# A change to a kernel

A Trainium2 kernel in raw Bass. Each change is traced through the code before it is run; then its result is given, and at the end why.

## The inputs

The reference program's inputs, by name, type and shape:

~~~text
L0_attn_x: float32 [4, 2048, 256]
L0_attn_Wq: float32 [256, 256]
L0_attn_Wk: float32 [256, 256]
L0_attn_Wv: float32 [256, 256]
L0_attn_Wo: float32 [256, 256]
L0_attn_bo: float32 [256]
L0_ffn_w1: float32 [8, 256, 128]
L0_ffn_b1: float32 [8, 128]
L0_ffn_w2: float32 [8, 128, 256]
L0_ffn_b2: float32 [8, 256]
L0_ffn_centroids: float32 [8, 256]
L0_ffn_w_route: float32 [8, 256]
~~~

## The kernel

This version passes the check below. Parts that the changes do not touch are left out, as marked.

~~~python
from contextlib import ExitStack
import concourse.bass as bass
from concourse import mybir
F32 = mybir.dt.float32
BF16 = mybir.dt.bfloat16
F32R = mybir.dt.float32r
I32 = mybir.dt.int32
ALU = mybir.AluOpType
ACT = mybir.ActivationFunctionType
AX = mybir.AxisListType
P = 128
B, N, D = 4, 2048, 256
H, HD = 16, 16
E, F = 8, 128
CH = 512
NC = N // CH
NCH = B * NC
TT = CH // P
KD = D // P
# ... lines 20 to 25 left out
PRODUCTS = ((0, 0), (0, 1), (1, 0))
LEAD = 2
def done(n):
    return n + 1 + LEAD
def two_before(n):
    return n - 1 + LEAD
def wait_alone(eng, semaphore, value, passed):
    eng.wait_ge(semaphore, value)
    eng.sem_inc(passed, 1)
def layer_kernel(nc, x, wqkv, wo, bo, w1, b1, w2, b2, cent, wr, cos, sin, tri, ident, out):
    ctx = ExitStack()
    with ctx:
        def sb(name, shape, dt=F32):
            return ctx.enter_context(nc.sbuf_tensor(name, shape, dt))
        def sem(name):
            return ctx.enter_context(nc.semaphore(name))
# ... lines 42 to 44 left out
        bank = ctx.enter_context(nc.psum_tensor("bank", [P, 8, CH], F32))
        ident_sb = sb("ident_sb", [P, P])
# ... lines 47 to 53 left out
def load_const(nc, ctx, sb, sem, ident, ident_sb):
    loaded = sem("ident_loaded")
    with nc.Block() as block:
        @block.sync
        def _(sp):
            sp.dma_start(ident_sb[:], ident).then_inc(loaded, 16)
            sp.wait_ge(loaded, 16)
def project(nc, ctx, x, wqkv, cos, sin, ident_sb, bank, parts_dram, v_dram):
    def sb(name, shape, dt=F32):
        return ctx.enter_context(nc.sbuf_tensor(name, shape, dt))
    def sem(name):
        return ctx.enter_context(nc.semaphore(name))
    NT = 2 * KD
    w_in = sb("a_w_in", [P, KD, 3 * D])
    w = [sb(f"a_w{i}", [P, KD, 3 * D], F32R) for i in range(2)]
    cos_sb = sb("cos_sb", [P, N])
    sin_sb = sb("sin_sb", [P, N])
    x_sb = [sb(f"a_x{u}", [P, TT, D]) for u in range(2)]
    xn = [sb(f"a_xn{u}", [P, TT, D]) for u in range(2)]
    xnT = [[sb(f"a_xnT{u}{i}", [P, KD, CH], F32R) for i in range(2)] for u in range(2)]
    stats = sb("a_stats", [P, TT, 6])
# ... lines 75 to 80 stand in the diff
    rot = [sb(f"a_rot{u}", [P, NT, CH]) for u in range(2)]
    rest = sb("a_rest", [P, NT, CH])
    parts = [sb(f"a_parts{u}", [P, 3, NT, CH], BF16) for u in range(2)]
    v_sb = [sb(f"a_v{u}", [P, TT, H, 2 * HD]) for u in range(2)]
    passed = sem("a_passed")
    weights_loaded = sem("a_weights_loaded")
    x_loaded = [sem(f"a_x_loaded{u}") for u in range(2)]
    parts_stored = [sem(f"a_parts_stored{u}") for u in range(2)]
    v_stored = [sem(f"a_v_stored{u}") for u in range(2)]
    consts_set = sem("a_consts_set")
# ... lines 91 to 96 stand in the diff
    xnT_ready = sem("a_xnT_ready")
    w_high_ready = sem("a_w_high_ready")
    w_ready = sem("a_w_ready")
# ... lines 100 to 119 stand in the diff
    with nc.Block() as block:
        @block.sync
        def _(sp):
            def load_x(n, u):
                sp.dma_start(x_sb[u][:], x[bass.ds(n * CH, CH), :].rearrange("(t p) d -> p t d", p=P))\
                  .then_inc(x_loaded[u], 16)
            load_x(0, 0)
            sp.dma_start(w_in[:], wqkv.rearrange("(k p) n -> p k n", p=P)).then_inc(weights_loaded, 16)
# ... lines 128 to 136 stand in the diff
                for t in range(TT):
                    sp.dma_start(v_dram[bass.ds(b, 1), :, :, c * TT + t, :].rearrange("o p g r -> p (o g) r"),
                                 v_sb[u][:, t].rearrange("p (g j) r -> p g (j r)", g=NG)).then_inc(v_stored[u], 16)
                wait_alone(sp, part2_ready, done(n) * 2, passed)
                for i in range(3):
                    for q in range(2):
                        sp.dma_start(parts_dram[i, q, bass.ds(b, 1), :, c * CH:(c + 1) * CH]
                                     .rearrange("o (k p) t -> p (o k) t", p=P),
                                     parts[u][:, i, KD * q:KD * (q + 1)]).then_inc(parts_stored[u], 16)
            over_chunks(body)(sp)
            for u in range(2):
                sp.wait_ge(v_stored[u], 16 * TT * (NCH // 2 + 1))
                sp.wait_ge(parts_stored[u], 16 * 6 * (NCH // 2 + 1))
        @block.tensor
        def _(pe):
            def transposes(n, u):
                pe.wait_ge(xn_ready, done(n))
                pe.wait_ge(xnT_ready, done(n) - 1)
                for k in range(KD):
                    for t in range(TT):
                        mm = pe.transpose(bank[:, k, t * P:(t + 1) * P], xn[u][:, t, k * P:(k + 1) * P], ident_sb[:])
                mm.then_inc(xnT_summed, 1)
# ... lines 159 to 177 stand in the diff
                    for k in range(KD):
                        for i, (a, z) in enumerate(PRODUCTS):
                            mm = pe.matmul(bank[:, 6 + t // 2, (t % 2) * D:(t % 2 + 1) * D],
                                           xnT[u][a][:, k, t * P:(t + 1) * P], w[z][:, k, 2 * D:3 * D],
                                           start=(k + i == 0), stop=(k == KD - 1 and i == 2))
                mm.then_inc(v_summed, 1)
            over_chunks(body)(pe)
# ... lines 185 to 224 stand in the diff
        @block.gpsimd
# ... lines 226 to 231 stand in the diff
                pool.sem_inc(v_stored[u], 16 * TT)
            def rests(n, u, q):
                of = slice(KD * q, KD * (q + 1))
                pool.wait_ge(part0_ready, n * 2 + q + 1)
                nc.gpsimd.tensor_tensor(rest[:, of], rot[u][:, of], parts[u][:, 0, of],
                                        ALU.subtract).then_inc(rest_ready, 1)
            def last_part(n, u, q):
                of = slice(KD * q, KD * (q + 1))
# ... lines 240 to 260 stand in the diff
                ins.then_inc(ln_step, 1)
                wait_alone(dve, ln_step, n * LN_STEPS + 1, passed)
# ... lines 263 to 282 stand in the diff
                nc.vector.stream_shuffle(swapped[q][:], bank[:, 2 + KD * q:2 + KD * (q + 1), :],
# ... lines 284 to 304 stand in the diff
        return ctx.enter_context(nc.sbuf_tensor(name, shape, dt))
    def sem(name):
        return ctx.enter_context(nc.semaphore(name))
# ... lines 308 to 316 left out
    passed = sem("b_passed")
# ... lines 318 to 342 left out
            def load(b, g, u):
                for to, picked, q in ((q_sb, QPART, 0), (k_sb, KPART, 1)):
                    for r, part in enumerate(picked):
                        sp.dma_start(to[u][r * HD:(r + 1) * HD, :, :],
                                     parts_dram[part, q, bass.ds(b, 1), g * JH * HD:(g + 1) * JH * HD, :]
                                     .rearrange("o (j d) t -> d (o j) t", d=HD)).then_inc(qkv_loaded[u], 16)
                sp.dma_start(v_sb[u][:].rearrange("p k j r -> p (k j r)"),
                             v_dram[bass.ds(b, 1), :, g].rearrange("o p k r -> (o p) (k r)")).then_inc(qkv_loaded[u], 16)
# ... lines 351 to 455 left out
def experts(nc, ctx, x, wo, bo, w1, b1, w2, b2, cent, wr, ident_sb, bank, att_dram, out):
    def sb(name, shape, dt=F32):
        return ctx.enter_context(nc.sbuf_tensor(name, shape, dt))
    def sem(name):
        return ctx.enter_context(nc.semaphore(name))
    wo_in = sb("c_wo_in", [P, KD, D])
    w1_in = sb("c_w1_in", [P, KD, E, F])
    w2_in = sb("c_w2_in", [P, E, D])
    wo_sb = [sb(f"c_wo{i}", [P, KD, D], F32R) for i in range(2)]
    bo_sb = sb("c_bo", [P, TT, D])
    w1_sb = [sb(f"c_w1{i}", [P, KD, E, F], F32R) for i in range(2)]
    b1_sb = sb("c_b1", [P, E])
    w2_sb = [sb(f"c_w2{i}", [P, E, D], F32R) for i in range(2)]
    b2_sb = sb("c_b2", [E, D])
# ... lines 470 to 475 left out
    minus_half = sb("c_minus_half", [P, TT])
# ... lines 477 to 479 left out
    x_sb = [sb(f"c_x{u}", [P, TT, D]) for u in range(2)]
    x2 = [sb(f"c_x2{u}", [P, TT, D]) for u in range(2)]
    xn = [sb(f"c_xn{u}", [P, TT, D]) for u in range(2)]
    xnT32 = [sb(f"c_xnT32{u}", [P, KD, CH]) for u in range(2)]
    xnT = [[sb(f"c_xnT{u}{i}", [P, KD, CH], F32R) for i in range(2)] for u in range(2)]
    scoresT = sb("c_scoresT", [P, P])
    stats = sb("c_stats", [P, TT, 6])
    mv = sb("c_mv", [P, TT, 2])
    var_eps = sb("c_var_eps", [P, TT])
    rstd = sb("c_rstd", [P, TT])
    sq = sb("c_sq", [P, TT])
    root = sb("c_root", [P, TT])
    length = [sb(f"c_length{u}", [P, TT]) for u in range(2)]
# ... lines 493 to 499 left out
    gates = [sb(f"c_gates{u}", [P, TT, E]) for u in range(2)]
    gatesT = sb("c_gatesT", [E, CH])
    HB = 4
    hid32 = [sb(f"c_hid32{i}", [P, CH]) for i in range(HB)]
    hid = [sb(f"c_hid{i}", [P, E, CH], F32R) for i in range(2)]
    acc = [sb(f"c_acc{u}", [P, TT, D]) for u in range(2)]
    y = [sb(f"c_y{u}", [P, TT, D]) for u in range(2)]
    passed = sem("c_passed")
    weights_loaded = sem("c_weights_loaded")
    att_loaded = [sem(f"c_att_loaded{u}") for u in range(2)]
    out_stored = [sem(f"c_out_stored{u}") for u in range(2)]
    consts_set = sem("c_consts_set")
    cent_step = sem("c_cent_step")
    cent_rooted = sem("c_cent_rooted")
# ... lines 514 to 519 stand in the diff
    rstd_ready = sem("c_rstd_ready")
    xn_ready = sem("c_xn_ready")
    xnT_summed = sem("c_xnT_summed")
    xnT_high_ready = sem("c_xnT_high_ready")
    xnT_ready = sem("c_xnT_ready")
    weights_high = sem("c_weights_high")
    weights_ready = sem("c_weights_ready")
    att_high = sem("c_att_high")
    att_ready = sem("c_att_ready")
    scoresT_summed = sem("c_scoresT_summed")
    scoresT_ready = sem("c_scoresT_ready")
    hid32_ready = sem("c_hid32_ready")
    hid_high = sem("c_hid_high")
    scores_summed = sem("c_scores_summed")
    gate_step = sem("c_gate_step")
    exps_ready = sem("c_exps_ready")
    gates_ready = sem("c_gates_ready")
    gatesT_summed = sem("c_gatesT_summed")
    gatesT_ready = sem("c_gatesT_ready")
    hid_summed = sem("c_hid_summed")
    hid_ready = sem("c_hid_ready")
# ... lines 541 to 556 stand in the diff
            def load(n, u):
                sp.dma_start(att_sb[u][:], att_dram[bass.ds(n, 1)].rearrange("o (k p) t -> p (o k) t", p=P))\
                  .then_inc(att_loaded[u], 16)
                sp.dma_start(x_sb[u][:], x[bass.ds(n * CH, CH), :].rearrange("(t p) d -> p t d", p=P))\
                  .then_inc(att_loaded[u], 16)
            weights = [(cent_sb[:], cent), (wr_sb[:], wr), (wo_in[:], wo.rearrange("(k p) n -> p k n", p=P)),
                       (w1_in[:, 0], w1[:, 0:P, :].rearrange("e p f -> p e f")),
# ... lines 564 to 590 stand in the diff
                            mm = pe.matmul(bank[:, 2 + t // 2, (t % 2) * D:(t % 2 + 1) * D],
                                           att[u][a][:, k, t * P:(t + 1) * P], wo_sb[z][:, k, :],
                                           start=(k + i == 0), stop=(k == KD - 1 and i == 2))
                mm.then_inc(o_summed, 1)
            def turned(n, u):
                pe.wait_ge(xn_ready, done(n))
                pe.wait_ge(xnT_ready, done(n) - 1)
                for k in range(KD):
                    for t in range(TT):
                        mm = pe.transpose(bank[:, 4 + k, t * P:(t + 1) * P], xn[u][:, t, k * P:(k + 1) * P], ident_sb[:])
                mm.then_inc(xnT_summed, 1)
            def routed(n, u):
                pe.wait_ge(xnT_ready, done(n))
                for k in range(KD):
                    for t in range(TT):
                        mm = pe.matmul(bank[32 * t:32 * (t + 1), 2, 0:P], route[:, k, :],
                                       xnT32[u][:, k, t * P:(t + 1) * P], start=(k == 0), stop=(k == KD - 1))
                mm.then_inc(scoresT_summed, 1)
# ... lines 609 to 714 stand in the diff
            nc.gpsimd.memset(minus_half[:], -0.5).then_inc(consts_set, 1)
            nc.gpsimd.memset(half[:], 0.5).then_inc(consts_set, 1)
            pool.wait_ge(consts_set, 2)
            pool.wait_ge(cent_step, 2)
# ... lines 719 to 749 stand in the diff
            for u in range(2):
                dve.sem_inc(out_stored[u], 16)
            dve.wait_ge(weights_loaded, 16 * WEIGHTS)
# ... lines 753 to 758 stand in the diff
            nc.vector.reciprocal(cent_n[:], cent_s[:]).then_inc(cent_step, 1)
            dve.wait_ge(cent_step, 3)
            nc.vector.tensor_scalar(cent_sb[:], cent_sb[:], cent_n[:, 0:1], None, ALU.mult).then_inc(cent_step, 1)
            dve.wait_ge(routeT_summed, 1)
# ... lines 763 to 802 stand in the diff
                if stage == 4:
                    wait_alone(dve, gate_step, n * GATE_STAGES + stage, passed)
                elif stage > 0:
                    dve.wait_ge(gate_step, n * GATE_STAGES + stage)
                if stage == 0:
                    dve.wait_ge(xn_ready, done(n))
                    link(nc.vector.tensor_scalar(length[u][:], length[u][:], 1e-12, None, ALU.max))
                if stage == 1:
                    link(nc.vector.reciprocal(length[u][:], length[u][:]))
                if stage == 2:
# ... lines 813 to 836 left out
                if stage == 10:
                    nc.vector.tensor_tensor(gates[u][:], kept[:], total[:].unsqueeze(2).to_broadcast([P, TT, E]),
                                            ALU.mult).then_inc(gates_ready, 1)
            def add(n, i, u, m):
                e, a = m // 2, m % 2
                dve.wait_ge(y_summed, n * YB + m + 1)
                if m >= 2:
                    dve.wait_ge(y_added, n * YB + m - 1 + LEAD * YB)
                if e < E:
                    for t in (2 * a, 2 * a + 1):
                        ins = nc.vector.scalar_tensor_tensor(
                            out=acc[u][:, t], in0=bank[:, 6 + m % 2, (t % 2) * D:(t % 2 + 1) * D],
                            scalar=gates[u][:, t, e:e + 1], in1=(x2 if e == 0 else acc)[u][:, t],
                            op0=ALU.mult, op1=ALU.add)
                else:
                    if a == 0:
                        dve.wait_ge(out_stored[u], 16 * (i + 1))
                    ins = nc.vector.tensor_tensor(y[u][:, 2 * a:2 * a + 2],
# ... lines 855 to 874 stand in the diff
    import concourse.bacc as bacc
    from concourse.bass_utils import run_bass_kernel_spmd
# ... lines 877 to 899 left out
~~~

## The check

Each version is built for the chip and then run in the instruction-level simulator with its race detector on. The run must end, and the outputs must be finite and agree with the reference within bounds. A version can fail by a data race, a semaphore race, a deadlock, NaN or inf, wrong values, a read of memory that it has not written, or a refusal by the build. The simulator fills memory that was never written with NaN and refuses most reads of bytes that still belong to an earlier tile.

## Change 1, to the kernel above

~~~diff
--- before.py
+++ after.py
@@ -75,6 +75,7 @@
     mv = sb("a_mv", [P, TT, 2])
     std = sb("a_std", [P, TT, 1])
     rstd = sb("a_rstd", [P, TT, 1])
+    shift = sb("a_shift", [P, TT, 1])
     eps = sb("a_eps", [P, 1])
     cosed = [sb(f"a_cosed{q}", [P, KD, CH]) for q in range(2)]
     swapped = [sb(f"a_swapped{q}", [P, KD, CH]) for q in range(2)]
@@ -91,6 +92,8 @@
     ln_step = sem("a_ln_step")
     var_ready = sem("a_var_ready")
     std_ready = sem("a_std_ready")
+    shift_ready = sem("a_shift_ready")
+    halves_ready = sem("a_halves_ready")
     xn_ready = sem("a_xn_ready")
     xnT_summed = sem("a_xnT_summed")
     xnT_high_ready = sem("a_xnT_high_ready")
@@ -100,20 +103,21 @@
     qk_summed = sem("a_qk_summed")
     v_summed = sem("a_v_summed")
     v_ready = sem("a_v_ready")
+    q_step = sem("a_q_step")
     rope_step = sem("a_rope_step")
-    rot_ready = sem("a_rot_ready")
+    rot_ready = [sem("a_q_rot_ready"), sem("a_k_rot_ready")]
     part0_ready = sem("a_part0_ready")
     rest_ready = sem("a_rest_ready")
     part1_ready = sem("a_part1_ready")
     part2_ready = sem("a_part2_ready")
-    LN_STEPS, ROPE_STEPS = 2, 3 * 2
+    LN_STEPS, ROPE_STEPS = 2, 2 + 2
     def over_chunks(body):
         def run(eng):
             with eng.Fori(0, B - 1) as b:
                 for c in range(NC):
-                    body(eng, b, c, False)
+                    body(eng, b, c, NC)
             for c in range(NC):
-                body(eng, B - 1, c, c == NC - 1)
+                body(eng, B - 1, c, NC - 1 - c)
         return run
     def halves(b, c):
         return b * (NC // 2) + c // 2 + 1
@@ -128,9 +132,9 @@
             sp.dma_start(cos_sb[:], cos).then_inc(weights_loaded, 16)
             sp.dma_start(sin_sb[:], sin).then_inc(weights_loaded, 16)
             load_x(1, 1)
-            def body(sp, b, c, last):
+            def body(sp, b, c, ahead):
                 n, u = b * NC + c, c % 2
-                if not (isinstance(n, int) and n + 2 >= NCH):
+                if ahead >= 2:
                     wait_alone(sp, xn_ready, done(n), passed)
                     load_x(n + 2, u)
                 wait_alone(sp, v_ready, done(n), passed)
@@ -159,19 +163,21 @@
             pe.sem_inc(xnT_summed, LEAD)
             transposes(0, 0)
             pe.wait_ge(w_ready, 1)
-            def body(pe, b, c, last):
+            def body(pe, b, c, ahead):
                 n, u = b * NC + c, c % 2
                 pe.wait_ge(xnT_ready, done(n))
                 for t in range(NT):
-                    if t % KD == 0:
-                        pe.wait_ge(rot_ready, n * 2 + t // KD + 1)
+                    if t == 0:
+                        pe.wait_ge(rot_ready[0], n + 1)
+                    if t == KD:
+                        pe.wait_ge(halves_ready, n + 1)
                     for k in range(KD):
                         for i, (a, z) in enumerate(PRODUCTS):
                             mm = pe.matmul(bank[:, 2 + t, :], w[a][:, k, t * P:(t + 1) * P], xnT[u][z][:, k, :],
                                            start=(k + i == 0), stop=(k == KD - 1 and i == 2))
                     if t % KD == KD - 1:
                         mm.then_inc(qk_summed, 1)
-                if not last:
+                if ahead >= 1:
                     transposes(n + 1, 1 - u)
                 pe.wait_ge(v_ready, done(n) - 1)
                 for t in range(TT):
@@ -185,40 +191,52 @@
         @block.scalar
         def _(act):
             act.sem_inc(v_ready, LEAD)
+            act.sem_inc(xn_ready, LEAD)
             act.wait_ge(weights_loaded, 48)
             nc.scalar.copy(w[0][:], w_in[:]).then_inc(w_high_ready, 1)
             def spread(n):
                 act.wait_ge(var_ready, n + 1)
                 nc.scalar.activation(std[:], mv[:, :, 1:2], ACT.Sqrt, bias=eps[:, 0:1]).then_inc(std_ready, 1)
+            def normed(n, u):
+                act.wait_ge(shift_ready, n + 1)
+                act.wait_ge(xnT_summed, two_before(n))
+                for t in range(TT):
+                    ins = nc.scalar.activation(xn[u][:, t], x_sb[u][:, t], ACT.Identity, bias=shift[:, t],
+                                               scale=rstd[:, t])
+                ins.then_inc(xn_ready, 1)
             def turned(n, u):
                 act.wait_ge(xnT_summed, done(n))
                 nc.scalar.copy(xnT[u][0][:], bank[:, 0:KD, :]).then_inc(xnT_high_ready, 1)
             def part(i, n, u, q):
                 of = slice(KD * q, KD * (q + 1))
                 if i == 0:
-                    act.wait_ge(rot_ready, (n + 1) * 2 + q + 1)
+                    act.wait_ge(rot_ready[q], n + 2)
                     nc.scalar.copy(parts[u][:, 0, of], rot[u][:, of]).then_inc(part0_ready, 1)
                 else:
                     act.wait_ge(rest_ready, n * 2 + q + 1)
                     nc.scalar.copy(parts[u][:, 1, of], rest[:, of]).then_inc(part1_ready, 1)
             act.wait_ge(consts_set, 3)
             spread(0)
+            normed(0, 0)
+            spread(1)
             turned(0, 0)
-            def body(act, b, c, last):
+            def body(act, b, c, ahead):
                 n, u = b * NC + c, c % 2
-                if not last:
-                    spread(n + 1)
+                if ahead >= 1:
+                    normed(n + 1, 1 - u)
                 act.wait_ge(parts_stored[u], 16 * 6 * halves(b, c))
                 part(0, n, u, 0)
-                if not last:
+                if ahead >= 1:
                     turned(n + 1, 1 - u)
+                if ahead >= 2:
+                    spread(n + 2)
+                part(1, n, u, 0)
                 act.wait_ge(v_summed, n + 1)
                 act.wait_ge(v_stored[u], 16 * TT * halves(b, c))
                 for a in range(2):
                     ins = nc.scalar.copy(v_sb[u][:, 2 * a:2 * a + 2, :, 0:HD],
                                          bank[:, 6 + a, :].rearrange("p (t h d) -> p t h d", t=2, h=H))
                 ins.then_inc(v_ready, 1)
-                part(1, n, u, 0)
                 part(0, n, u, 1)
                 part(1, n, u, 1)
             over_chunks(body)(act)
@@ -226,6 +244,7 @@
         def _(pool):
             nc.gpsimd.memset(eps[:], 1e-5).then_inc(consts_set, 1)
             pool.sem_inc(part2_ready, LEAD * 2)
+            pool.sem_inc(rot_ready[1], 1)
             for u in range(2):
                 nc.gpsimd.memset(v_sb[u][:, :, :, HD:2 * HD], 1.0).then_inc(consts_set, 1)
                 pool.sem_inc(parts_stored[u], 16 * 6)
@@ -240,21 +259,21 @@
                 pool.wait_ge(part1_ready, n * 2 + q + 1)
                 nc.gpsimd.tensor_tensor(parts[u][:, 2, of], rest[:, of], parts[u][:, 1, of],
                                         ALU.subtract).then_inc(part2_ready, 1)
-            def body(pool, b, c, last):
+            def body(pool, b, c, ahead):
                 n, u = b * NC + c, c % 2
                 rests(n, u, 0)
                 last_part(n, u, 0)
+                pool.wait_ge(halves_ready, n + 2)
+                nc.gpsimd.tensor_tensor(rot[u][:, KD:], cosed[1][:], swapped[1][:], ALU.add).then_inc(rot_ready[1], 1)
                 rests(n, u, 1)
                 last_part(n, u, 1)
             over_chunks(body)(pool)
         @block.vector
         def _(dve):
-            dve.sem_inc(xn_ready, LEAD)
-            dve.sem_inc(rot_ready, 2)
+            dve.sem_inc(rot_ready[0], 1)
+            dve.sem_inc(halves_ready, 1)
             dve.sem_inc(xnT_ready, LEAD)
-            dve.wait_ge(w_high_ready, 1)
-            nc.vector.tensor_tensor(w[1][:], w_in[:], w[0][:].bitcast(F32), ALU.subtract).then_inc(w_ready, 1)
-            def norm(n, loads, u):
+            def statistics(n, loads, u):
                 dve.wait_ge(x_loaded[u], 16 * loads)
                 for t in range(TT):
                     ins = nc.vector.bn_stats(stats[:, t], x_sb[u][:, t])
@@ -263,20 +282,18 @@
                 for t in range(TT):
                     ins = nc.vector.bn_aggr(mv[:, t], stats[:, t])
                 ins.then_inc(var_ready, 1)
+            def factors(n):
                 dve.wait_ge(std_ready, n + 1)
+                dve.wait_ge(xn_ready, done(n) - 1)
                 nc.vector.reciprocal(rstd[:], std[:]).then_inc(ln_step, 1)
                 dve.wait_ge(ln_step, n * LN_STEPS + 2)
-                dve.wait_ge(xnT_summed, two_before(n))
-                for t in range(TT):
-                    ins = nc.vector.tensor_scalar(xn[u][:, t], x_sb[u][:, t], mv[:, t, 0:1], rstd[:, t],
-                                                  ALU.subtract, ALU.mult)
-                ins.then_inc(xn_ready, 1)
+                nc.vector.scalar_tensor_tensor(out=shift[:], in0=mv[:, :, 0:1], scalar=-1.0, in1=rstd[:],
+                                               op0=ALU.mult, op1=ALU.mult).then_inc(shift_ready, 1)
             def lows(n, u):
                 dve.wait_ge(xnT_high_ready, n + 1)
                 nc.vector.tensor_tensor(xnT[u][1][:], bank[:, 0:KD, :], xnT[u][0][:].bitcast(F32),
                                         ALU.subtract).then_inc(xnT_ready, 1)
             def rotate(n, u, c, q):
-                of = slice(KD * q, KD * (q + 1))
                 def table(of_angles):
                     return of_angles[:, c * CH:(c + 1) * CH].unsqueeze(1).to_broadcast([P, KD, CH])
                 wait_alone(dve, qk_summed, n * 2 + q + 1, passed)
@@ -284,21 +301,33 @@
                                          [i ^ 1 for i in range(32)]).then_inc(rope_step, 1)
                 nc.vector.tensor_tensor(cosed[q][:], bank[:, 2 + KD * q:2 + KD * (q + 1), :], table(cos_sb),
                                         ALU.mult).then_inc(rope_step, 1)
-                dve.wait_ge(rope_step, n * ROPE_STEPS + 3 * q + 1)
-                nc.vector.tensor_tensor(swapped[q][:], swapped[q][:], table(sin_sb), ALU.mult).then_inc(rope_step, 1)
-                dve.wait_ge(rope_step, n * ROPE_STEPS + 3 * q + 3)
-                nc.vector.tensor_tensor(rot[u][:, of], cosed[q][:], swapped[q][:], ALU.add).then_inc(rot_ready, 1)
-            norm(0, 1, 0)
+                dve.wait_ge(rope_step, n * ROPE_STEPS + 2 * q + 1)
+                ins = nc.vector.tensor_tensor(swapped[q][:], swapped[q][:], table(sin_sb), ALU.mult)
+                if q == 1:
+                    ins.then_inc(halves_ready, 1)
+                    return
+                ins.then_inc(q_step, 1)
+                dve.wait_ge(q_step, n + 1)
+                nc.vector.tensor_tensor(rot[u][:, 0:KD], cosed[0][:], swapped[0][:], ALU.add).then_inc(rot_ready[0], 1)
+            statistics(0, 1, 0)
+            factors(0)
+            dve.wait_ge(w_high_ready, 1)
+            nc.vector.tensor_tensor(w[1][:], w_in[:], w[0][:].bitcast(F32), ALU.subtract).then_inc(w_ready, 1)
+            statistics(1, 1, 1)
+            factors(1)
             lows(0, 0)
-            def body(dve, b, c, last):
+            def body(dve, b, c, ahead):
                 n, u = b * NC + c, c % 2
-                if not last:
-                    norm(n + 1, halves(b, c + 1), 1 - u)
                 dve.wait_ge(part2_ready, two_before(n) * 2)
                 rotate(n, u, c, 0)
-                if not last:
+                if ahead >= 2:
+                    statistics(n + 2, halves(b, c) + 1, u)
+                if ahead >= 1:
                     lows(n + 1, 1 - u)
+                dve.wait_ge(rot_ready[1], n + 1)
                 rotate(n, u, c, 1)
+                if ahead >= 2:
+                    factors(n + 2)
             over_chunks(body)(dve)
 def attend(nc, ctx, tri, bank, parts_dram, v_dram, att_dram):
     def sb(name, shape, dt=F32):
@@ -514,6 +543,7 @@
     routeT_summed = sem("c_routeT_summed")
     route_ready = sem("c_route_ready")
     o_summed = sem("c_o_summed")
+    x_added = sem("c_x_added")
     x2_ready = sem("c_x2_ready")
     ln_step = sem("c_ln_step")
     var_ready = sem("c_var_ready")
@@ -541,16 +571,17 @@
     y_summed = sem("c_y_summed")
     y_added = sem("c_y_added")
     YB = (E + 1) * TT // 2
+    LN_STEPS = 2
     GATE_STAGES = 10
     WEIGHTS = 8 + TT
     with nc.Block() as block:
-        def over_chunks(body):
+        def over_chunks(body, apart=1):
             def run(eng):
-                with eng.Fori(0, NCH // 2 - 1) as i:
-                    body(eng, i, 0, False)
-                    body(eng, i, 1, False)
-                body(eng, NCH // 2 - 1, 0, False)
-                body(eng, NCH // 2 - 1, 1, True)
+                with eng.Fori(0, NCH // 2 - apart) as i:
+                    for u in range(2):
+                        body(eng, i, u, 2 * i + u, 2 * apart)
+                for n in range(NCH - 2 * apart, NCH):
+                    body(eng, n // 2, n % 2, n, NCH - 1 - n)
             return run
         @block.sync
         def _(sp):
@@ -564,27 +595,28 @@
                        (w1_in[:, 1], w1[:, P:D, :].rearrange("e p f -> p e f")), (b1_sb[:], b1),
                        (w2_in[:], w2.rearrange("e f d -> f e d")), (b2_sb[:], b2)]
             weights += [(bo_sb[:, t], bo.partition_broadcast(P)) for t in range(TT)]
+            load(0, 0)
             for k, (to, source) in enumerate(weights):
                 sp.dma_start(to, source).then_inc(weights_loaded, 16)
-            load(0, 0)
             load(1, 1)
-            def body(sp, i, u, last):
-                n = 2 * i + u
-                if not isinstance(i, int):
-                    wait_alone(sp, x2_ready, done(n), passed)
-                    load(n + 2, u)
-                wait_alone(sp, y_added, (done(n)) * YB, passed)
+            sp.wait_ge(att_ready, 1)
+            sp.wait_ge(x_added, 1)
+            load(2, 0)
+            def body(sp, i, u, n, ahead):
+                if ahead >= 3:
+                    sp.wait_ge(att_ready, n + 2)
+                    wait_alone(sp, x_added, n + 2, passed)
+                    load(n + 3, 1 - u)
+                wait_alone(sp, y_added, done(n) * YB, passed)
                 sp.dma_start(out[bass.ds(n * CH, CH), :].rearrange("(t p) d -> p t d", p=P), y[u][:])\
                   .then_inc(out_stored[u], 16)
-            over_chunks(body)(sp)
+            over_chunks(body, apart=2)(sp)
             for u in range(2):
                 sp.wait_ge(out_stored[u], 16 * (NCH // 2 + 1))
         @block.tensor
         def _(pe):
             def projected(n, u):
                 pe.wait_ge(att_ready, n + 1)
-                pe.wait_ge(gates_ready, done(n) - 1)
-                pe.wait_ge(gatesT_ready, two_before(n))
                 for t in range(TT):
                     for k in range(KD):
                         for i, (a, z) in enumerate(PRODUCTS):
@@ -609,106 +641,131 @@
             def scored_back(n):
                 pe.wait_ge(scoresT_ready, n + 1)
                 pe.transpose(bank[:, 2, P:2 * P], scoresT[:], ident_sb[:]).then_inc(scores_summed, 1)
+            def first_product(n, u, e):
+                pe.wait_ge(xnT_ready, done(n))
+                pe.wait_ge(hid32_ready, n * E + e - 1 + LEAD * E)
+                for k in range(KD):
+                    for i, (a, z) in enumerate(PRODUCTS):
+                        mm = pe.matmul(bank[:, e % 2, :], w1_sb[a][:, k, e, :], xnT[u][z][:, k, :],
+                                       start=(k + i == 0), stop=(k == KD - 1 and i == 2))
+                mm.then_inc(hid_summed, 1)
+            def second_product(n, e):
+                pe.wait_ge(hid_ready, n * E + e + 1)
+                for t in range(TT):
+                    m = e * TT // 2 + t // 2
+                    if t % 2 == 0:
+                        pe.wait_ge(y_added, n * YB + m - 1 + LEAD * YB)
+                    for i, (a, z) in enumerate(PRODUCTS):
+                        mm = pe.matmul(bank[:, 6 + m % 2, (t % 2) * D:(t % 2 + 1) * D],
+                                       hid[a][:, e, t * P:(t + 1) * P], w2_sb[z][:, e, :],
+                                       start=(i == 0), stop=(i == 2))
+                    if t % 2 == 1:
+                        mm.then_inc(y_summed, 1)
+            def turned_gates(n, u):
+                pe.wait_ge(gates_ready, n + 1)
+                for t in range(TT):
+                    mm = pe.transpose(bank[0:E, 3, t * P:(t + 1) * P], gates[u][:, t, :], ident_sb[:])
+                mm.then_inc(gatesT_summed, 1)
+            def last_bias(n):
+                pe.wait_ge(gatesT_ready, n + 1)
+                for t in range(TT):
+                    m = E * TT // 2 + t // 2
+                    if t % 2 == 0:
+                        pe.wait_ge(y_added, n * YB + m - 1 + LEAD * YB)
+                    mm = pe.matmul(bank[:, 6 + m % 2, (t % 2) * D:(t % 2 + 1) * D],
+                                   gatesT[:, t * P:(t + 1) * P], b2_sb[:], start=True, stop=True)
+                    if t % 2 == 1:
+                        mm.then_inc(y_summed, 1)
             pe.sem_inc(xnT_summed, LEAD)
             pe.wait_ge(weights_loaded, 16 * WEIGHTS)
+            pe.wait_ge(weights_ready, 1)
+            projected(0, 0)
             pe.wait_ge(cent_step, 4)
             for k in range(KD):
                 pe.transpose(bank[:, 4, k * 2 * E:k * 2 * E + E], cent_sb[:, k * P:(k + 1) * P], ident_sb[0:E, 0:E])
                 mm = pe.transpose(bank[:, 4, k * 2 * E + E:(k + 1) * 2 * E], wr_sb[:, k * P:(k + 1) * P], ident_sb[0:E, 0:E])
             mm.then_inc(routeT_summed, 1)
             pe.wait_ge(route_ready, 2)
-            pe.wait_ge(weights_ready, 1)
-            projected(0, 0)
             turned(0, 0)
+            pe.wait_ge(x2_ready, 1)
+            projected(1, 1)
+            pe.wait_ge(weights_ready, 2)
+            for e in range(E):
+                first_product(0, 0, e)
+            turned(1, 1)
             routed(0, 0)
             scored_back(0)
-            def body(pe, i, u, last):
-                n = 2 * i + u
-                if not last:
-                    projected(n + 1, 1 - u)
+            def body(pe, i, u, n, ahead):
                 for e in range(E):
-                    pe.wait_ge(hid32_ready, n * E + e - 1 + LEAD * E)
-                    for k in range(KD):
-                        for i, (a, z) in enumerate(PRODUCTS):
-                            mm = pe.matmul(bank[:, e % 2, :], w1_sb[a][:, k, e, :], xnT[u][z][:, k, :],
-                                           start=(k + i == 0), stop=(k == KD - 1 and i == 2))
-                    mm.then_inc(hid_summed, 1)
-                if not last:
-                    turned(n + 1, 1 - u)
-                pe.wait_ge(gates_ready, done(n))
-                for t in range(TT):
-                    mm = pe.transpose(bank[0:E, 3, t * P:(t + 1) * P], gates[u][:, t, :], ident_sb[:])
-                mm.then_inc(gatesT_summed, 1)
-                for e in range(E):
-                    if e == 1 and not last:
-                        routed(n + 1, 1 - u)
-                    if e == 2 and not last:
+                    second_product(n, e)
+                    if ahead >= 1:
+                        first_product(n + 1, 1 - u, e)
+                    if e == 0:
+                        turned_gates(n, u)
+                        if ahead >= 1:
+                            routed(n + 1, 1 - u)
+                    if e == 1 and ahead >= 1:
                         scored_back(n + 1)
-                    pe.wait_ge(hid_ready, n * E + e + 1)
-                    for t in range(TT):
-                        m = e * TT // 2 + t // 2
-                        if t % 2 == 0:
-                            pe.wait_ge(y_added, n * YB + m - 2 + LEAD * YB + 1)
-                        for i, (a, z) in enumerate(PRODUCTS):
-                            mm = pe.matmul(bank[:, 6 + m % 2, (t % 2) * D:(t % 2 + 1) * D],
-                                           hid[a][:, e, t * P:(t + 1) * P], w2_sb[z][:, e, :],
-                                           start=(i == 0), stop=(i == 2))
-                        if t % 2 == 1:
-                            mm.then_inc(y_summed, 1)
-                pe.wait_ge(gatesT_ready, done(n))
-                for t in range(TT):
-                    m = E * TT // 2 + t // 2
-                    if t % 2 == 0:
-                        pe.wait_ge(y_added, n * YB + m - 2 + LEAD * YB + 1)
-                    mm = pe.matmul(bank[:, 6 + m % 2, (t % 2) * D:(t % 2 + 1) * D],
-                                   gatesT[:, t * P:(t + 1) * P], b2_sb[:], start=True, stop=True)
-                    if t % 2 == 1:
-                        mm.then_inc(y_summed, 1)
+                    if e == 4 and ahead >= 2:
+                        pe.wait_ge(gate_step, (n + 1) * GATE_STAGES + 3)
+                        pe.wait_ge(gatesT_ready, n + 1)
+                        projected(n + 2, u)
+                if ahead >= 2:
+                    turned(n + 2, u)
+                last_bias(n)
             over_chunks(body)(pe)
         @block.scalar
         def _(act):
             act.sem_inc(hid32_ready, LEAD * E)
-            act.sem_inc(gatesT_ready, LEAD)
             def att_highs(n, i, u):
                 act.wait_ge(att_loaded[u], 32 * (i + 1))
-                act.wait_ge(x2_ready, two_before(n))
+                act.wait_ge(o_summed, n - 1) if not isinstance(n, int) or n >= 2 else None
                 nc.scalar.copy(att[u][0][:], att_sb[u][:]).then_inc(att_high, 1)
             def turned(n, u):
                 act.wait_ge(xnT_summed, done(n))
                 nc.scalar.copy(xnT[u][0][:], bank[:, 4:4 + KD, :]).then_inc(xnT_high_ready, 1)
+                nc.scalar.copy(xnT32[u][:], bank[:, 4:4 + KD, :]).then_inc(xnT_high_ready, 1)
             def scores_out(n):
                 act.wait_ge(scoresT_summed, n + 1)
                 nc.scalar.copy(scoresT[:], bank[:, 2, 0:P]).then_inc(scoresT_ready, 1)
             def exped(n):
                 act.wait_ge(gate_step, n * GATE_STAGES + 6)
                 nc.scalar.activation(exps[:], shifted[:], ACT.Exp).then_inc(exps_ready, 1)
+            def hidden(n, e):
+                act.wait_ge(hid_summed, n * E + e + 1)
+                if not isinstance(n, int) or n * E + e >= HB:
+                    act.wait_ge(hid_ready, n * E + e + 1 - HB)
+                nc.scalar.activation(hid32[e % HB][:], bank[:, e % 2, :], ACT.Gelu, bias=b1_sb[:, e:e + 1])\
+                  .then_inc(hid32_ready, 1)
+                act.wait_ge(hid32_ready, n * E + e + 1 + LEAD * E)
+                nc.scalar.copy(hid[0][:, e, :], hid32[e % HB][:]).then_inc(hid_high, 1)
             act.wait_ge(weights_loaded, 16 * WEIGHTS)
             nc.scalar.copy(wo_sb[0][:], wo_in[:]).then_inc(weights_high, 1)
             att_highs(0, 0, 0)
             nc.scalar.copy(w1_sb[0][:], w1_in[:]).then_inc(weights_high, 1)
+            att_highs(1, 0, 1)
             nc.scalar.copy(w2_sb[0][:], w2_in[:]).then_inc(weights_high, 1)
-            att_highs(1, 0, 1)
             turned(0, 0)
+            for e in range(E):
+                hidden(0, e)
+            turned(1, 1)
             scores_out(0)
             exped(0)
-            def body(act, i, u, last):
-                n = 2 * i + u
+            def body(act, i, u, n, ahead):
                 for e in range(E):
-                    act.wait_ge(hid_summed, n * E + e + 1)
-                    act.wait_ge(hid_ready, n * E + e + 1 - HB) if e >= HB else None
-                    nc.scalar.activation(hid32[e % HB][:], bank[:, e % 2, :], ACT.Gelu, bias=b1_sb[:, e:e + 1])\
-                      .then_inc(hid32_ready, 1)
-                    act.wait_ge(hid32_ready, n * E + e + 1 + LEAD * E)
-                    nc.scalar.copy(hid[0][:, e, :], hid32[e % HB][:]).then_inc(hid_high, 1)
-                if not last:
-                    turned(n + 1, 1 - u)
-                act.wait_ge(gatesT_summed, n + 1)
-                nc.scalar.copy(gatesT[:], bank[0:E, 3, :]).then_inc(gatesT_ready, 1)
-                if not last:
-                    scores_out(n + 1)
-                    if not isinstance(i, int):
+                    if ahead >= 1:
+                        hidden(n + 1, e)
+                    if e == 0:
+                        act.wait_ge(gatesT_summed, n + 1)
+                        nc.scalar.copy(gatesT[:], bank[0:E, 3, :]).then_inc(gatesT_ready, 1)
+                        if ahead >= 1:
+                            scores_out(n + 1)
+                    if e == 2 and ahead >= 2:
                         att_highs(n + 2, i + 1, u)
-                    exped(n + 1)
+                    if e == 5 and ahead >= 1:
+                        exped(n + 1)
+                if ahead >= 2:
+                    turned(n + 2, u)
             over_chunks(body)(act)
         @block.gpsimd
         def _(pool):
@@ -719,31 +776,46 @@
             nc.gpsimd.tensor_tensor(cent_s[:], cent_n[:], half[0:E, 0:1], ALU.pow).then_inc(cent_rooted, 1)
             def roots(n):
                 pool.wait_ge(var_ready, n + 1)
+                nc.gpsimd.tensor_tensor(rstd[:], var_eps[:], minus_half[:], ALU.pow).then_inc(rstd_ready, 1)
                 nc.gpsimd.tensor_tensor(root[:], sq[:], half[:], ALU.pow).then_inc(rstd_ready, 1)
-                nc.gpsimd.tensor_tensor(rstd[:], var_eps[:], minus_half[:], ALU.pow).then_inc(rstd_ready, 1)
             def att_lows(n, u):
                 pool.wait_ge(att_high, n + 1)
                 nc.gpsimd.tensor_tensor(att[u][1][:], att_sb[u][:], att[u][0][:].bitcast(F32),
                                         ALU.subtract).then_inc(att_ready, 1)
+            def x_and_bias(n, i, u):
+                pool.wait_ge(att_loaded[u], 32 * (i + 1))
+                if not isinstance(n, int) or n >= 2:
+                    pool.wait_ge(y_added, (n - 2) * YB + 2 + LEAD * YB)
+                nc.gpsimd.tensor_tensor(x2[u][:], x_sb[u][:], bo_sb[:], ALU.add).then_inc(x_added, 1)
+            def low(n, e):
+                pool.wait_ge(hid_high, n * E + e + 1)
+                nc.gpsimd.tensor_tensor(hid[1][:, e, :], hid32[e % HB][:], hid[0][:, e, :].bitcast(F32),
+                                        ALU.subtract).then_inc(hid_ready, 1)
+            pool.wait_ge(weights_loaded, 16 * WEIGHTS)
             att_lows(0, 0)
+            x_and_bias(0, 0, 0)
             att_lows(1, 1)
             roots(0)
-            def body(pool, i, u, last):
-                n = 2 * i + u
+            x_and_bias(1, 0, 1)
+            for e in range(E):
+                low(0, e)
+                if e == 1:
+                    roots(1)
+            def body(pool, i, u, n, ahead):
                 for e in range(E):
-                    pool.wait_ge(hid_high, n * E + e + 1)
-                    nc.gpsimd.tensor_tensor(hid[1][:, e, :], hid32[e % HB][:], hid[0][:, e, :].bitcast(F32),
-                                            ALU.subtract).then_inc(hid_ready, 1)
-                    if e == 2 and not last:
-                        roots(n + 1)
-                if not isinstance(i, int):
-                    att_lows(n + 2, u)
+                    if ahead >= 1:
+                        low(n + 1, e)
+                    if ahead >= 2:
+                        if e == 1:
+                            x_and_bias(n + 2, i + 1, u)
+                        if e == 2:
+                            att_lows(n + 2, u)
+                        if e == 5:
+                            roots(n + 2)
             over_chunks(body)(pool)
         @block.vector
         def _(dve):
-            dve.sem_inc(x2_ready, LEAD)
             dve.sem_inc(xn_ready, LEAD)
-            dve.sem_inc(gates_ready, LEAD)
             dve.sem_inc(xnT_ready, LEAD)
             nc.vector.memset(route[:], 0.0).then_inc(route_ready, 1)
             dve.sem_inc(y_added, LEAD * YB)
@@ -753,6 +825,8 @@
             nc.vector.tensor_tensor(cent_sq[:], cent_sb[:], cent_sb[:], ALU.mult).then_inc(cent_step, 1)
             dve.wait_ge(cent_step, 1)
             nc.vector.tensor_reduce(cent_n[:], cent_sq[:], AX.X, ALU.add).then_inc(cent_step, 1)
+            dve.wait_ge(weights_high, 1)
+            nc.vector.tensor_tensor(wo_sb[1][:], wo_in[:], wo_sb[0][:].bitcast(F32), ALU.subtract).then_inc(weights_ready, 1)
             dve.wait_ge(cent_rooted, 1)
             nc.vector.tensor_scalar(cent_s[:], cent_s[:], 1e-12, None, ALU.max).then_inc(cent_rooted, 1)
             dve.wait_ge(cent_rooted, 2)
@@ -763,40 +837,37 @@
             dve.wait_ge(route_ready, 1)
             nc.vector.tensor_copy(route[:, :, 0:2 * E], bank[:, 4, 0:KD * 2 * E].rearrange("p (k e) -> p k e", k=KD))\
               .then_inc(route_ready, 1)
-            for k, (to, source) in enumerate(((wo_sb, wo_in), (w1_sb, w1_in), (w2_sb, w2_in))):
-                dve.wait_ge(weights_high, k + 1)
-                ins = nc.vector.tensor_tensor(to[1][:], source[:], to[0][:].bitcast(F32), ALU.subtract)
-            ins.then_inc(weights_ready, 1)
             def lows(n, u):
-                dve.wait_ge(xnT_high_ready, n + 1)
-                nc.vector.tensor_copy(xnT32[u][:], bank[:, 4:4 + KD, :])
+                dve.wait_ge(xnT_high_ready, 2 * (n + 1))
                 nc.vector.tensor_tensor(xnT[u][1][:], bank[:, 4:4 + KD, :], xnT[u][0][:].bitcast(F32),
                                         ALU.subtract).then_inc(xnT_ready, 1)
-            def norm(n, i, u):
-                dve.wait_ge(att_loaded[u], 32 * (i + 1))
-                nc.vector.tensor_tensor(x2[u][:], x_sb[u][:], bo_sb[:], ALU.add).then_inc(ln_step, 1)
-                dve.wait_ge(ln_step, n * 3 + 1)
-                dve.wait_ge(o_summed, n + 1)
-                nc.vector.tensor_tensor(x2[u][:], bank[:, 2:4, :].rearrange("p a (b d) -> p (a b) d", b=2), x2[u][:],
-                                        ALU.add).then_inc(x2_ready, 1)
-                dve.wait_ge(x2_ready, done(n))
-                for t in range(TT):
-                    ins = nc.vector.bn_stats(stats[:, t], x2[u][:, t])
-                ins.then_inc(ln_step, 1)
-                wait_alone(dve, ln_step, n * 3 + 2, passed)
-                for t in range(TT):
-                    ins = nc.vector.bn_aggr(mv[:, t], stats[:, t])
-                ins.then_inc(ln_step, 1)
-                dve.wait_ge(ln_step, n * 3 + 3)
-                nc.vector.tensor_scalar(sq[:], mv[:, :, 1], float(D), None, ALU.mult)
-                nc.vector.tensor_scalar(var_eps[:], mv[:, :, 1], 1e-5, None, ALU.add).then_inc(var_ready, 1)
-                dve.wait_ge(rstd_ready, 2 * (n + 1))
-                dve.wait_ge(xnT_summed, two_before(n))
-                nc.vector.tensor_tensor(length[u][:], root[:], rstd[:], ALU.mult)
-                for t in range(TT):
-                    ins = nc.vector.tensor_scalar(xn[u][:, t], x2[u][:, t], mv[:, t, 0:1], rstd[:, t:t + 1],
-                                                  ALU.subtract, ALU.mult)
-                ins.then_inc(xn_ready, 1)
+            def norm(n, u, stage):
+                if stage == 0:
+                    dve.wait_ge(x_added, n + 1)
+                    dve.wait_ge(o_summed, n + 1)
+                    nc.vector.tensor_tensor(x2[u][:], bank[:, 2:4, :].rearrange("p a (b d) -> p (a b) d", b=2), x2[u][:],
+                                            ALU.add).then_inc(x2_ready, 1)
+                if stage == 1:
+                    dve.wait_ge(x2_ready, n + 1)
+                    for t in range(TT):
+                        ins = nc.vector.bn_stats(stats[:, t], x2[u][:, t])
+                    ins.then_inc(ln_step, 1)
+                if stage == 2:
+                    wait_alone(dve, ln_step, n * LN_STEPS + 1, passed)
+                    for t in range(TT):
+                        ins = nc.vector.bn_aggr(mv[:, t], stats[:, t])
+                    ins.then_inc(ln_step, 1)
+                    dve.wait_ge(ln_step, n * LN_STEPS + 2)
+                    nc.vector.tensor_scalar(sq[:], mv[:, :, 1], float(D), None, ALU.mult)
+                    nc.vector.tensor_scalar(var_eps[:], mv[:, :, 1], 1e-5, None, ALU.add).then_inc(var_ready, 1)
+                if stage == 3:
+                    dve.wait_ge(rstd_ready, 2 * (n + 1))
+                    dve.wait_ge(xnT_summed, two_before(n))
+                    nc.vector.tensor_tensor(length[u][:], root[:], rstd[:], ALU.mult)
+                    for t in range(TT):
+                        ins = nc.vector.tensor_scalar(xn[u][:, t], x2[u][:, t], mv[:, t, 0:1], rstd[:, t:t + 1],
+                                                      ALU.subtract, ALU.mult)
+                    ins.then_inc(xn_ready, 1)
             def gate(n, u, stage):
                 def link(ins):
                     ins.then_inc(gate_step, 1)
@@ -855,20 +926,28 @@
                                                   bank[:, 6 + m % 2, :].rearrange("p (b d) -> p b d", b=2),
                                                   acc[u][:, 2 * a:2 * a + 2], ALU.add)
                 ins.then_inc(y_added, 1)
-            norm(0, 0, 0)
+            for stage in range(4):
+                norm(0, 0, stage)
+            dve.wait_ge(weights_high, 2)
+            nc.vector.tensor_tensor(w1_sb[1][:], w1_in[:], w1_sb[0][:].bitcast(F32), ALU.subtract).then_inc(weights_ready, 1)
             lows(0, 0)
+            for stage in range(4):
+                norm(1, 1, stage)
+            dve.wait_ge(weights_high, 3)
+            nc.vector.tensor_tensor(w2_sb[1][:], w2_in[:], w2_sb[0][:].bitcast(F32), ALU.subtract).then_inc(weights_ready, 1)
+            lows(1, 1)
             for stage in range(GATE_STAGES + 1):
                 gate(0, 0, stage)
-            def body(dve, i, u, last):
-                n = 2 * i + u
-                if not last:
-                    norm(n + 1, i + u, 1 - u)
-                    lows(n + 1, 1 - u)
-                dve.wait_ge(gates_ready, done(n))
+            def body(dve, i, u, n, ahead):
+                dve.wait_ge(gates_ready, n + 1)
                 for m in range(YB):
                     add(n, i, u, m)
-                    if not last and 0 <= m - 7 <= GATE_STAGES:
-                        gate(n + 1, 1 - u, m - 7)
+                    if ahead >= 1 and 0 <= m - 4 <= GATE_STAGES:
+                        gate(n + 1, 1 - u, m - 4)
+                    if ahead >= 2 and m in (9, 10, 11, 13):
+                        norm(n + 2, u, (9, 10, 11, 13).index(m))
+                if ahead >= 2:
+                    lows(n + 2, u)
             over_chunks(body)(dve)
 def kernel(**inputs):
     import numpy as np
~~~

### Trace

1. The hunks in order.
- a-phase names: `shift`, `shift_ready`, `halves_ready`, `q_step`; `rot_ready` becomes a pair; ROPE_STEPS 6 to 4; `ahead` replaces `last`.
- a SP and PE: loads run under `ahead >= 2`; bank 2-3 and 4-5 reuse is guarded by `rot_ready[0]` and `halves_ready`.
- a ACT: `normed` moves here, using `shift`, `rstd`, `xn`, `x_sb`.
- a Pool: the K half of the rotary add (`rot`, `cosed[1]`, `swapped[1]`).
- a DVE: norm is split into `statistics` and `factors`; the prologue is reordered.
- c names: `x_added`, LN_STEPS; `over_chunks` takes `apart`.
- c SP: loads run three ahead. c PE: prologue with `projected`, `first_product`, `turned`, `routed`; a new body.
- c ACT: `hidden`, and `xnT32` copied here. c Pool: `x_and_bias`, `low`.
- c DVE: the weight lows become three separate increments of `weights_ready`; `norm` runs in stages.

2. Phase a, normalisation buffers. `rstd` and `shift` are single. Could `factors(n)` overwrite them under `normed(n-1)`? It waits `dve.wait_ge(xn_ready, done(n) - 1)`. For n=0 that is 2, given by ACT's LEAD; for n=1 it is 3, met by `normed(0)`; for n=7 it is 9, met by `normed(6)`. `std` for n+1 is rewritten after `var_ready` n+2, which DVE raises after its reciprocal of n. `mv` is read by `spread(n)` before `std_ready`, and `factors(n)` waits on that before any later `bn_aggr`. These close. An ACTIVATE computes `func(scale * in + bias)` with `[128,1]` pointer operands, as the Trainium skill says under "ScalarE: Activation LUTs", so x·rstd − mean·rstd is legal and correct.

3. Phase a counts. `statistics(n + 2, halves(b, c) + 1, u)`: n=0 gives 2 loads on u=0, and chunk 2 is that buffer's second load. n=5 (b=1, c=1) gives 4; chunk 7 is the fourth on u=1. The last call is n=13, where `ahead` is 2. `ln_step` for chunk n is 2n+1 then 2n+2, and `factors(n+1)` precedes `statistics(n+2)`. The counts hold.

4. Phase a rotary. `rot_ready[1]` starts at 1 and gains 1 per Pool add, so `dve.wait_ge(rot_ready[1], n + 1)` means the add of n-1 has read `cosed[1]` and `swapped[1]`. `pool.wait_ge(halves_ready, n + 2)` is met by chunk n's multiply, issued after the `cosed` write on the strict-FIFO Vector queue. PE's `halves_ready, n + 1` means chunk n-1's reads of banks 4-5 are finished. `rope_step` at 4n+2q+1 is the shuffle. It closes.

5. Phase a cycles. At n=0 ACT `turned(1)` needs PE `transposes(1)`, which needs `normed(1)`, which needs `factors(1)` in the prologue. `spread(2)` needs `statistics(2)`, which needs SP's load after `xn_ready` 3. In the middle, SP's load in body n needs only chunk n-1 finished and `normed(n)`. At the tail the `ahead` tests agree on all engines. No cycle is seen.

6. Phase c loads. `over_chunks(body, apart=2)` runs n=0..11 in the loop, then 12..15 with `ahead` 3,2,1,0; the last load is chunk 15 at n=12. `load(n + 3, 1 - u)` overwrites chunk n+1's buffers after `att_ready` n+2 and `x_added` n+2, so both readers are finished. `x2[u]` for n+2 is written after `y_added` n·18+2+36, the two adds that read it. This closes.

7. Phase c prologue cycles. DVE `norm(1)` needs `o_summed` 2, and `projected(1)` stands before `first_product(0)`. Its stage 3 needs `roots(1)`, placed after `low(0,1)`, which needs `hidden(0,1)` and hence `first_product(0,1)`. That needs `weights_ready` 2 and `xnT_ready` 3, both raised by DVE before `norm(1)`. No deadlock.

8. Weights. Formerly one increment followed all three lows. Now DVE gives `weights_ready` 1 after `wo_sb[1]`, 2 after `w1_sb[1]`, and 3 after
`nc.vector.tensor_tensor(w2_sb[1][:], w2_in[:], w2_sb[0][:].bitcast(F32), ALU.subtract).then_inc(weights_ready, 1)`.
PE waits `weights_ready, 1` and `weights_ready, 2`; no wait for 3 is printed, and PE's prologue and body are printed whole. Does anything else order the third low before `second_product(0, 0)`, which reads `w2_sb[z][:, 0, :]` with z=1?

9. The waits PE passes from `turned(1, 1)` on before that read, each followed back:
- `turned(1, 1)`: `xn_ready` 4, raised by DVE's `norm(1)` stage 3, which precedes the w2 low; `xnT_ready` 3 from `lows(0)`, earlier still.
- `routed(0, 0)`: `xnT_ready` 3 again.
- `scored_back(0)`: `scoresT_ready` 1 from ACT `scores_out(0)`. ACT's earlier waits on PE and Pool are `hid_summed`, `hid_ready`, `xnT_summed` up to 4. `exped(0)`, which waits on `gate_step`, comes after it.
- `hid_ready` 1 from Pool `low(0,0)`, preceded by `att_lows`, `roots(0)` and `x_and_bias`, whose latest DVE dependency is `var_ready` 1.
- `y_added` for m=0 is 35 and for m=1 is 36; DVE's opening `sem_inc` already gives 36.
None lies after the w2 low. The first PE wait that does is `gates_ready` 1 in `turned_gates(0, 0)`, after `second_product(0, 0)`.

10. Could ACT's order help? ACT writes `w2_sb[0]` before `turned(0, 0)`, so the high half is ordered through the hidden chain. The low half belongs to DVE. The Trainium skill's "Architecture — The Big Picture" says engines run in parallel and synchronise only through semaphores, so the write of `w2_sb[1][:, 0, :]` and PE's read are unordered. The write may well land first in time, since the score round trip follows `xn_ready` 4; that is no ordering.

11. Remaining places. `hid[0][:, e]` of n+1 is written after `first_product(n+1, e)`, issued on PE behind `second_product(n, e)`; PE matmuls complete in order. Bank 3 for `projected(n + 2)` waits `gatesT_ready` n+1. `hid32[e % HB]` waits `hid_ready` four back. The gate stages behind `gate_step` + 3 are partly left out, so the bank 2 guard cannot be fully checked.

12. Weighing: phase a and the phase c pipeline hold as far as printed. The one fault is the missing order between DVE's write of `w2_sb[1]` and PE's `second_product(0, 0)`. A detector that follows semaphores should report it whatever the timing; only if the read truly came first would unwritten memory appear. The forecast is a data race.

Verdict before the run: it fails with a data race (chance of passing: 6 in 100).

### Result

The version failed with a data race.

~~~text
RaceCondition: Single-core race (core 0)
READ(c_w21) without proper synchronization with prior op WRITE(c_w21) which is DVE instruction #588, but this READ is only synchronized with DVE instructions through #587.
Prior Instruction I-7027 : DVE TensorTensor wait:S[c_weights_high]>=3 out=[dt.float32r@c_w21_set:[[2048, 128], [1, 2048]]] in=[dt.float32@c_w2_in_set:[[2048, 128], [1, 2048]], dt.float32@c_w20_set:[[2048, 128], [1, 2048]]] op=AluOpType.subtract  update:S[c_weights_ready]++1
Current Instruction I-5480 :  PE Matmult out=[dt.float32@bank_set+3072:[[4096, 128], [1, 256]]] in=[dt.float32r@c_w21_set:[[2048, 128], [1, 256]], dt.float32r@c_hid0_set:[[4096, 128], [1, 128]]] start_tensor_calc=False stop_tensor_calc=False tile_size=(128, 128) tile_position=(0, 0) 
~~~

## Trying a fix

Steps 8 to 10 found it: `c_w21` is `w2_sb[1]`, DVE #588 is its subtract, which raises `weights_ready` to 3, and the PE Matmult reads it synchronised only through #587. PE needs a wait for 3 before `second_product(0, 0)`; placed after `scored_back(0)`, it stands once, outside the loop.

~~~diff
--- before.py
+++ after.py
@@ -696,4 +696,5 @@
             routed(0, 0)
             scored_back(0)
+            pe.wait_ge(weights_ready, 3)
             def body(pe, i, u, n, ahead):
                 for e in range(E):
~~~

Only DVE raises `weights_ready`, three times in order, so 3 means `w2_sb[1]` is written. The wait cannot close a cycle: before that subtract DVE needs `weights_high` 3 and `norm(1)`, whose PE work, `projected(1, 1)` and the first products, is already issued. No buffer or semaphore is added. The remaining risk is a later fault in the pipelined body, chiefly at the partly unprinted gate stages; the printed counts and bank reuse agree. Chance of passing: 88 in 100.

The patched version passed the check.

The run confirms the patch: the check now ends without a race (it was not run on a chip). It cures the fault, since the awaited count is raised by the write of `w2_sb[1]` itself. The wait also holds back the one product of `second_product(0, 0)` that stands before the first read of `w2_sb[1]`, once, outside the loop; the separate increments and the pipeline stay.

## Why change 1 failed

The deciding rule is in the Trainium skill's "Architecture — The Big Picture": engines synchronise only through semaphores, and unsynced access to the same memory is a real hazard. In the earlier kernel one increment followed all three subtractions, so `pe.wait_ge(weights_ready, 1)` covered `w2_sb[1]`. A chip would be exposed too: the matmul could take stale low parts. Whether the timing ever brings that about was not run.

The trace in hindsight. The forecast was right, and steps 8 and 9 decided it. One sentence of step 9 is false: the first PE wait that lies after the w2 low is not `gates_ready` 1 but `xnT_ready` 4 in `first_product(1, 1, 0)`, raised by `lows(1, 1)`, and it stands before `turned_gates(0, 0)`. It still comes after `second_product(0, 0)`, so the forecast does not change.

Step 11 left the bank 2 guard open because gate stages are left out. The patched version, which differs from the failing one by the single wait, settles that doubt for the check, along with the cycle questions of steps 5 and 7. Step 10's remark that the write may land first in time was not run on a chip.

To carry over. When one increment that covered several writes is split into one per write, list every reader of each written buffer and check that a wait for that buffer's own count, or for something ordered after that write, precedes its first read on each reading engine.
